# A change to a kernel

A Trainium2 kernel in raw Bass. Each change is traced through the code before it is run; then its result is given, and at the end why.

## The inputs

From the reference program:

~~~python
kernel_name = 'mk_rec_standalone_d1_rec_r8_160dc5'
~~~

The reference program's inputs, by name, type and shape:

~~~text
r_items: int32 [512, 50]
r_inputs: int32 [512, 50]
r_alias_inputs: int32 [512, 50]
L0_rec_item_features: float32 [12501, 128]
L0_rec_adj_row: int32 [150000]
L0_rec_adj_col: int32 [150000]
L0_rec_adj_val: float32 [150000]
L0_rec_emb: float32 [12501, 128]
L0_rec_w_1: float32 [256, 128]
L0_rec_w_2: float32 [128, 1]
L0_rec_glu1_w: float32 [128, 128]
L0_rec_glu1_b: float32 [128]
L0_rec_glu2_w: float32 [128, 128]
~~~

## The kernel

This version passes the check below. Parts that the changes do not touch are left out, as marked.

~~~python
from contextlib import ExitStack
import concourse.bass as bass
from concourse import mybir
ALU = mybir.AluOpType
ACT = mybir.ActivationFunctionType
AX_X = mybir.AxisListType.X
F32 = mybir.dt.float32
BF16 = mybir.dt.bfloat16
I32 = mybir.dt.int32
I16 = mybir.dt.int16
U8 = mybir.dt.uint8
P = 128
W_K = 12.0
EPS = 1e-12
LAYERS = 2
def ge(eng, sem, value):
    if isinstance(value, int) and value <= 0:
        return
    eng.wait_ge(sem, value)
def recommender_program(nc, items, inputs, alias, features, adj_row, adj_col, adj_val, emb,
                        w_1, w_2, glu1_w, glu1_b, glu2_w, out):
    B, L = items.shape
    N, D = emb.shape
    E = adj_row.shape[0]
    BT = B // P
    BUCKET = 256
    NB = -(-N // BUCKET)
    ROWS = NB * BUCKET
    COLS = E // P
    TAIL = E - COLS * P
    C = 8
    CA = 6
    SG = 8
    GR = -(-(COLS + 1) // (C * SG))
    R = 4
    NK = -(-(SG * C * P + NB * (R - 1)) // (R * P))
    LC = NK * R
    GC = SG * C
# ... lines 39 to 41 left out
    BIG = float(2 ** 23)
    KEPT = 7
    LAST = -(-(COLS + 1 - (GR - 1) * GC) // C)
# ... lines 45 to 48 left out
    Q = 4
    ECOLS = (GR * SG + Q) * C
    assert GR % 2 == 1 and C == 8 and NB == 49 and 1 < LAST < SG and SG % Q == 0
    assert SG * C * P + NB * (R - 1) + SKIP * R <= (P - 1) * LC and LC == 2 * (SKIP * R - 2)
# ... lines 53 to 76 stand in the diff
    NG = -(-L // LG)
    NR = 4
# ... lines 79 to 91 stand in the diff
        def sem(name):
            return ctx.enter_context(nc.semaphore(name))
        slots = nc.dram_tensor("sorted_edges", [NT * P // R, 2 * R], F32).ap()
        table1 = nc.dram_tensor("table1", [ROWS, D], F32).ap()
# ... lines 96 to 102 stand in the diff
            at[0] += words
            return v if dt == F32 else v.bitcast(dt)
# ... lines 105 to 116 left out
        iota_c = carve(big, LC * C // 2, BF16).rearrange("p (c t) -> p c t", t=C)
        hot_c = carve(big, Q * LC * C // 2, BF16).rearrange("p (h c t) -> p h c t", h=Q, t=C)
# ... lines 119 to 126 stand in the diff
        begun = carve(ring, NK * P)
        blank = ring[:, at[0] - NK * P:at[0] - NK * P + 2 * NT].rearrange("p (x w) -> p x w", w=2)
        assert 2 * NT <= NK * P + GR * NB
        gofs = carve(ring, GR * NB).rearrange("p (g b) -> p g b", g=GR)
# ... lines 131 to 150 stand in the diff
        ysum = carve(big, 2 * LG * P).rearrange("p (s n) -> p s n", s=2)
# ... lines 152 to 159 left out
        junk = carve(big, D)
# ... lines 161 to 167 stand in the diff
        ident = sb("ident", [P, P])
        ones = sb("ones", [P, P])
# ... lines 170 to 187 stand in the diff
        at[0] = 0
# ... lines 189 to 201 left out
        iota_p = sb("iota_p", [P, P])
# ... lines 203 to 211 stand in the diff
        posf = sb("posf", [P, GC])
# ... lines 213 to 243 left out
        bank = [ctx.enter_context(nc.psum_tensor(f"bank{i}", [P, 512], F32)) for i in range(8)]
# ... lines 245 to 267 left out
        s_ls = sem("s_ls")
# ... lines 269 to 275 stand in the diff
        s_hc = sem("s_hc")
# ... lines 277 to 279 left out
        s_pm = sem("s_pm")
        s_bg = sem("s_bg")
        s_dst = sem("s_dst")
        s_to = sem("s_to")
# ... lines 284 to 286 left out
        s_mtr = sem("s_mtr")
        s_mtc = sem("s_mtc")
        s_mta = sem("s_mta")
        s_meta = sem("s_meta")
        s_meta0 = sem("s_meta0")
# ... lines 292 to 299 stand in the diff
        s_t1w = sem("s_t1w")
# ... lines 301 to 315 left out
        s_gn = sem("s_gn")
# ... lines 317 to 323 stand in the diff
        s_hT = sem("s_hT")
# ... lines 325 to 341 left out
        s_scv = sem("s_scv")
# ... lines 343 to 349 stand in the diff
        FULL, LEFT = N // BUCKET, N % BUCKET
# ... lines 351 to 359 left out
        def _(sp):
# ... lines 361 to 373 left out
            sp.dma_start(big[0:NT - full * P, full * 2 * P:(full + 1) * 2 * P], lines[full * P:NT, :]
                         ).then_inc(s_meta, 16)
# ... lines 376 to 379 left out
            def own_rows(source, first, h):
                for a in range(0, HALF, AT_ONCE):
                    _, starts = nc.values_load_multi_w_load_instructions(
                        own_at[0:1, bass.ds(first + a, AT_ONCE)], engines=[mybir.EngineType.SP],
                        min_val=0, max_val=LINE * (N - 1), skip_runtime_bounds_check_because=HELD)
# ... lines 385 to 398 stand in the diff
                sp.dma_start(big_rows[:, 0:FULL, :], source[0:FULL * BUCKET, :].rearrange("(b p q) d -> p b (q d)", p=P, q=2)
                             ).then_inc(landed, 16)
                sp.dma_start(big_rows[0:LEFT // 2, FULL, :],
                             source[FULL * BUCKET:N - 1, :].rearrange("(p q) d -> p (q d)", q=2)).then_inc(landed, 16)
                sp.dma_start(big_rows[LEFT // 2:LEFT // 2 + 1, FULL, 0:D], source[N - 1:N, :]).then_inc(landed, 16)
            sp.wait_ge(s_fz, 1)
            table_rows(emb, s_eld)
            sp.wait_ge(s_acc[M - 1], PER + 1)
            for r in range(NB // GRP):
                a, b = GRP * r, GRP * (r + 1)
                sp.dma_start(tab[0][:, a:b, :], acc_rows[:, a:b, :]).then_inc(s_t1w, 16)
# ... lines 410 to 427 left out
            for i in range(4):
                sp.wait_ge(s_out[i], 16 * ((total - i + 3) // 4))
        @block.gpsimd
        def _(pool):
            pool.iota(iota_bc[:, :, :], [[1, NB], [0, GC]], base=0, channel_multiplier=0,
                      allow_small_or_imprecise_dtypes=True).then_inc(s_cst, 1)
            pool.memset(onesb[:, :], 1.0).then_inc(s_cst, 1)
            pool.memset(ones[:, :], 1.0).then_inc(s_cst, 1)
            pool.memset(ident[:, :], 0.0).then_inc(s_cst, 1)
            pool.wait_ge(s_cst, 4)
            pool.affine_select(out=ident[:, :], in_=ident[:, :], compare_op=ALU.not_equal, fill=1.0, base=0,
                               pattern=[[-1, P]], channel_multiplier=1).then_inc(s_cst, 1)
# ... lines 440 to 446 stand in the diff
            pool.iota(iota_c[:, :, :], [[1, LC], [0, C]], base=-(LC // 2), channel_multiplier=0,
# ... lines 448 to 468 left out
            def scatter(g, h, blocks=NK, skip=0):
# ... lines 470 to 476 left out
                pool.tensor_tensor(gate[:, 2:3], gate[:, 1:2], gate[:, 1:2], ALU.add).then_inc(s_free, 1)
# ... lines 478 to 483 left out
            pool.memset(block_id_l[0:1, 0:SKIPL], FAR).then_inc(s_lat, 1)
            pool.sem_inc(s_free, 3)
            pool.wait_ge(s_zero, 16)
            with pool.Fori(0, GR // 2) as i:
# ... lines 488 to 510 stand in the diff
                half = bt % 2
                for l in range(L):
                    if l % LG == 0:
# ... lines 514 to 518 left out
                        if bt >= 2:
                            pool.wait_ge(s_wd, L * (bt - 2) + min(L, LG * (k + 1)))
# ... lines 521 to 524 left out
        def _(act):
# ... lines 526 to 535 left out
            act.copy(g1T[:, :], bank[5][:, 0:D]).then_inc(s_wTc, 1)
            act.copy(g2T[:, :], bank[5][:, D:2 * D]).then_inc(s_wTc, 1)
            act.copy(eT[:, :], bank[5][:, 2 * D:2 * D + L]).then_inc(s_wTc, 1)
            act.wait_ge(s_pos, 1)
# ... lines 540 to 546 stand in the diff
                act.wait_ge(s_free, g + 2)
                act.copy(moved[:, h, :, :].rearrange("p c w -> p w c"),
                         group_bank(h)[:, 0:2 * LC].rearrange("p (w c) -> p w c", w=2)).then_inc(s_gev, 1)
            def payloads(g, s, h):
                n, r = SG * g + s, s % Q
                act.wait_ge(s_hc, n + 1)
                act.wait_ge(s_pm, n + 1)
                act.copy(idle[:, r:r + 1], ones[:, 0:1])
                for t in range(CA):
                    if s == 1 and t == C // 4:
                        act.wait_ge(s_pm, SG * g + Q)
# ... lines 558 to 567 left out
                payloads(GR - 1, s, 0)
# ... lines 569 to 592 stand in the diff
                        own_at[1:2, bass.ds(first + a, AT_ONCE)], engines=[mybir.EngineType.Activation],
                        min_val=0, max_val=LINE * (N - 1), skip_runtime_bounds_check_because=HELD)
# ... lines 595 to 607 stand in the diff
            for c in range(2):
# ... lines 609 to 611 left out
            act.wait_ge(s_acc[M - 1], LAYERS * PER + 1)
# ... lines 613 to 669 left out
        def _(dve):
# ... lines 671 to 677 left out
            def link(ins):
                chain[0] += 1
                ins.then_inc(s_v, 1)
                dve.wait_ge(s_v, chain[0])
# ... lines 682 to 696 left out
            for g in range(GR):
                dve.wait_ge(s_h, g + 1)
                dve.tensor_reduce(gcnt[:, g, :], group_bank(g)[:, 0:NB * C].rearrange("p (b t) -> p b t", t=C),
                                  AX_X, ALU.add).then_inc(s_red, 1)
# ... lines 701 to 709 left out
            link(last)
# ... lines 711 to 723 stand in the diff
            link(dve.tensor_tensor(delta[:, :, 0:NB], gofs[:, :, :], lstart[:, 0:GR, 0:NB], ALU.subtract))
# ... lines 725 to 733 stand in the diff
            link(dve.scalar_tensor_tensor(code, bkt, 0.0, code, ALU.is_ge, ALU.mult))
# ... lines 735 to 745 stand in the diff
                dve.tensor_tensor(hot_c[:, r, :, :], row_c.unsqueeze(2).broadcast_to([P, LC, C]),
                                  place_c[:, h, s * C:(s + 1) * C].unsqueeze(1).broadcast_to([P, LC, C]),
                                  ALU.is_equal).then_inc(s_hc, 1)
            def hot_partitions(g, s, h):
                n, r = SG * g + s, s % Q
                dve.wait_ge(s_pm, n + 1)
                dve.tensor_tensor(at_p[:, r, :, :], row_p.unsqueeze(1).broadcast_to([P, C, P]),
                                  place_p[:, h, s * C:(s + 1) * C].unsqueeze(2).broadcast_to([P, C, P]),
                                  ALU.is_equal).then_inc(s_hp, 1)
# ... lines 755 to 795 left out
            def fold(g, step):
                rows = (49, 25, 13, 7, 4, 2, 1)
# ... lines 798 to 899 left out
            for s in range(LAST):
# ... lines 901 to 903 left out
                if s == 0:
# ... lines 905 to 935 stand in the diff
                dve.wait_ge(s_sess, 48)
# ... lines 937 to 955 left out
            def add_embeddings(c):
                dve.wait_ge(s_acc[M - 1], PER + T // M * (c + 1) + 1)
                dve.tensor_tensor(acc[:, bass.ds(2 * D * c, 2 * D)], acc[:, bass.ds(2 * D * c, 2 * D)],
                                  big[:, bass.ds(2 * D * c, 2 * D)], ALU.add).then_inc(s_ea, 1)
            def turns(layer, it, n):
                return it * (2 * T // M) + (PER * layer + n)
            def round_step(layer, c, it, h, last=False):
# ... lines 963 to 969 stand in the diff
                    if layer and u == 0:
                        dve.wait_ge(s_ea, c + 2 if not isinstance(c, int) else min(c, NB) + 2)
                    dve.wait_ge(s_acc[before], turns(layer, it, (s - 1) // M + 1 + (before == M - 1)))
                    add = dve.tensor_tensor(acc[:, bass.ds(off, BUCKET)], acc[:, bass.ds(off, BUCKET)],
# ... lines 974 to 980 stand in the diff
                if layer == 1 and not (isinstance(c, int) and c >= NB):
                    add_embeddings(c)
            dve.sem_inc(s_acc[M - 1], 1)
# ... lines 984 to 1032 left out
            dve.tensor_scalar(ginv2[:, :], ginv[:, :], 1.0 / (LAYERS + 1), None, ALU.mult).then_inc(s_gi, 1)
# ... lines 1034 to 1036 left out
                                bank[5 + g % 2][:, 0:2 * D].rearrange("d (q p) -> d q p", q=2)).then_inc(s_gnc, 1)
            dve.wait_ge(s_cw, 16 * (NB // GRP + 1))
# ... lines 1039 to 1045 stand in the diff
                        dve.wait_ge(s_v, h_at[l - 2])
                        last = dve.scalar_tensor_tensor(hsum[:, l % 4, :], seq[:, bt % 2, l, :],
# ... lines 1048 to 1118 left out
        def _(pe):
# ... lines 1120 to 1135 left out
            for g in range(GR):
                pe.matmul(bank[5][0:NB + 1, g:g + 1], lstart[0:1, g, :], ones[0:1, 0:1], start=True, stop=True)
                last = pe.matmul(bank[5][0:NB + 1, GR + g:GR + g + 1], dstep[0:1, g, :], ones[0:1, 0:1],
# ... lines 1139 to 1150 stand in the diff
                for s in range(SG):
# ... lines 1152 to 1191 left out
            for s in range(LAST):
# ... lines 1193 to 1216 stand in the diff
                    products(layer, c, 0, c)
# ... lines 1218 to 1224 left out
            pe.matmul(bank[4][:, 3 * P:3 * P + D], ident[:, row:row + 1].broadcast_to([P, P]),
                      ring[:, 2 * D * FULL + side * D:2 * D * FULL + (side + 1) * D], start=True, stop=True).then_inc(s_copy, 1)
# ... lines 1227 to 1237 left out
            def rows_in(bt, k):
# ... lines 1239 to 1245 stand in the diff
                last.then_inc(s_x, 1)
# ... lines 1247 to 1321 left out
~~~

## The check

Each version is built for the chip and then run in the instruction-level simulator with its race detector on. The run must end, and the outputs must be finite and agree with the reference within bounds. A version can fail by a data race, a semaphore race, a deadlock, NaN or inf, wrong values, a read of memory that it has not written, or a refusal by the build. The simulator fills memory that was never written with NaN and refuses most reads of bytes that still belong to an earlier tile.

## Change 1, to the kernel above

~~~diff
--- before.py
+++ after.py
@@ -53,24 +53,32 @@
     assert LAST * C * P + NB * (R - 1) + SKIPL * R <= (P - 1) * LCL and LCL == 2 * (SKIPL * R - 2)
     assert (LC - LCL) % (2 * R) == 0 and NKL < NK
     T = 24
-    NT = -(-((E + GR * NB * (R - 1) + NB * (P - 1)) // P) // T) * T
-    NST = NT // T
+    GT = -(-(E + GR * NB * (R - 1)) // P)
+    NT = -(-GT // T) * T
+    GST = NT // T
+    NU = GT + NB - 1
+    NP = -(-NU // T) * T
+    NST = NP // T
     FAR = float(2 ** 20)
     APART = 5
-    assert N + FAR + N < 2 ** 24 and (ROWS + P) <= 2 * L * D
+    assert N + FAR + N < 2 ** 24 and (ROWS + P) <= 2 * L * D and P * NP + P < 2 ** 22
     SR, PR, LEAD = 8, 6, 6
-    PACE, AHEAD = 8, 12
     LINE = 4 * D
     HALF, AT_ONCE = P // 2, 32
-    NOWN = NST - 3
+    NOWN = GST - 2
     M = 4
-    NU = -(-((E + GR * NB * (R - 1) + NB * (P - 1)) // P) // M) * M
+    NU = -(-NU // M) * M
     PER = NU // M
-    assert T % M == 0 and NT - T < NU <= NT
-    def tiles_of(c):
+    RING = 3 * T
+    BEHIND = RING - (NB - 1)
+    GRP4 = 4
+    NGRP = -(-GT // GRP4)
+    RW = 2 * L * D + D
+    assert T % M == 0 and NP - T < NU <= NP and NT - T < GT <= NT - GRP4 and BEHIND > 2 * GRP4
+    def passes_of(c):
         return min(T, NU - T * c) if isinstance(c, int) else T
     OPEN, NORMS = 5, 8
-    assert NST // 2 - 1 == L // 2 and HALF % AT_ONCE == 0 and NST % 2 == 0
+    assert NST // 2 - 1 == L // 2 and HALF % AT_ONCE == 0 and NST % 2 == 0 and NOWN % 6 == 0 and GST >= 8 and NST == NOWN + 4
     assert NT <= N and NST % 2 == 0 and SG % Q == 0 and D == P and 0 < TAIL < P and T % SR == 0 and T % PR == 0 and LEAD <= PR < SR
     LOOP = 2 * min(NST // 2 - 1, L // 2, NB // 2)
     LG = 4
@@ -79,13 +87,18 @@
     NS = -(-N // 512)
     REM = N - (NS - 1) * 512
     assert 2 * NG >= NS
-    TC = [T * (NST * n // 3) for n in range(4)]
+    PC = [NP // 3 * n for n in range(4)]
     HELD = "a column is held between 0 and N - 1, and an unused slot's is its tile's number, below NT <= N; a line has 512 bytes"
     FITS = "a tile's offset is 256 times the buckets that begin at or before it, less one: 0 to ROWS - 256"
     def is_own(j):
         return j % T == T - 1 and 1 <= j // T <= NOWN
-    FED = [sum(1 for j in range(u, NU, 2 * T) if not is_own(j)) for u in range(2 * T)]
-    assert T % 4 == 0 and max(TC[n + 1] - TC[n] for n in range(3)) <= 512
+    def landed_of(layer, gi):
+        c, q = divmod(gi, T // GRP4)
+        whole = [16 * sum(1 for k in range(GST) for j in range(T * k + GRP4 * q, min(T * k + GRP4 * q + GRP4, GT)) if not is_own(j))]
+        return layer * whole[0] + 16 * sum(1 for k in range(c + 1) for j in range(T * k + GRP4 * q, min(T * k + GRP4 * q + GRP4, GT))
+                                           if not is_own(j))
+    assert T % 4 == 0 and NP % 3 == 0 and NP // 3 <= 512 and NP - P * (NP // P) > 0 and P + NB - 1 <= 2 * P
+    HERE = "a pass's tile has its rows in one of RING slots: 0 to RING - 1, times D"
     with ExitStack() as ctx:
         def sb(name, shape, dt=F32):
             return ctx.enter_context(nc.sbuf_tensor(name, shape, dt))
@@ -96,7 +109,7 @@
         combined = nc.dram_tensor("combined", [ROWS + P * APART, D], F32).ap()
         acc = sb("acc", [P, ROWS])
         big = sb("big", [P, ROWS])
-        ring = sb("ring", [P, 2 * L * D])
+        ring = sb("ring", [P, RW])
         at = [0]
         def carve(base, words, dt=F32):
             v = base[:, at[0]:at[0] + words]
@@ -119,8 +132,7 @@
         pairs = carve(big, NB * (GC // 2 + 2) // 2, BF16).rearrange("p (b t) -> p b t", t=GC // 2 + 2)
         assert at[0] <= ROWS
         at[0] = 0
-        tile_iota = carve(ring, NT)
-        tile_ge = carve(ring, NT // 2, BF16)
+        slot_iota = carve(ring, NP)
         tally = ring[:, at[0]:at[0] + NB * GC].bitcast(BF16).rearrange("p (h b t) -> p h b t", h=2, t=GC)
         assert NB * GC <= Q * C * P
         at_p = carve(ring, Q * C * P).rearrange("p (h t n) -> p h t n", h=Q, t=C)
@@ -131,20 +143,24 @@
         delta = carve(ring, GR * (NB + 1)).rearrange("p (g b) -> p g b", g=GR)
         dstep = carve(ring, GR * (NB + 1)).rearrange("p (g b) -> p g b", g=GR)
         hot_b = carve(ring, NB * GC // 2, BF16).rearrange("p (b t) -> p b t", t=GC)
-        assert at[0] <= 2 * L * D
+        assert at[0] <= RW
+        behind = NP + Q * C * P + NK * P
+        tile_ge = ring[0:NB, behind:behind + NP]
+        assert NP <= GR * NB + 2 * GR * (NB + 1)
         sorted_rows = big[:, 0:-(-NT // P) * 2 * P].rearrange("p (m s w) -> p m s w", w=2, s=P)
         at[0] = -(-NT // P) * 2 * P
         own_lines = carve(big, NOWN * HALF * 2)[0:2, :].rearrange("o (k s w) -> o k s w", k=NOWN, w=2)
-        assert at[0] <= ROWS
+        pick = carve(big, -(-NT // P) * 2 * P).rearrange("p (m n) -> p m n", n=2 * P)
+        below = carve(big, NP // 3)
+        assert at[0] <= 2 * D * (N // BUCKET)
         at[0] = 0
-        m_lo = carve(ring, NT)
-        m_val = carve(ring, NT)
+        m_lo = carve(ring, NP)
+        m_val = carve(ring, NP)
         m_col = carve(ring, NT, I32)
-        m_code = ring[:, at[0] + 2 * T * D - NT:at[0] + 2 * T * D].bitcast(I32)
-        assert 2 * T * D - NT >= T * D
-        msg = carve(ring, 2 * T * D).rearrange("p (s d) -> p s d", d=D)
-        onehot = carve(ring, SR * BUCKET).rearrange("p (s r) -> p s r", r=BUCKET)
-        assert at[0] <= 2 * L * D
+        msg_flat = carve(ring, RING * D)
+        msg = msg_flat.rearrange("p (s d) -> p s d", d=D)
+        m_code = ring[:, at[0] - NT:at[0]].bitcast(I32)
+        assert at[0] <= RW and NT <= T * D
         at[0] = 0
         nh1 = carve(big, L * P)
         xT = carve(big, 2 * LG * P).rearrange("p (s n) -> p s n", s=2)
@@ -161,7 +177,7 @@
         rown = carve(big, 8)
         normed = carve(big, NR * 2 * D).rearrange("p (s q d) -> p s q d", s=NR, q=2)
         assert at[0] <= ROWS
-        seq = ring[:, :].rearrange("p (h l d) -> p h l d", h=2, l=L)
+        seq = ring[:, 0:2 * L * D].rearrange("p (h l d) -> p h l d", h=2, l=L)
         stage = sb("stage", [P, 4 * 512 * 2])
         ostage = stage[:, :].rearrange("p (s n) -> p s n", s=4)
         sqj = stage[:, 4 * D:6 * D].rearrange("p (q d) -> p q d", q=2)
@@ -170,18 +186,27 @@
         onesb = sb("onesb", [P, P], BF16)
         lower = sb("lower", [P, P], BF16)
         iota_r = sb("iota_r", [P, BUCKET])
-        iota_bc = sb("iota_bc", [P, NB, GC], BF16)
-        carry = sb("carry", [P, NB, GC // 2 + 2], BF16)
+        shared = sb("shared", [P, NB * (GC + GC // 2 + 2) // 2 + 1])
+        at[0] = 0
+        iota_bc = carve(shared, NB * GC // 2, BF16).rearrange("p (b t) -> p b t", t=GC)
+        carry = carve(shared, NB * (GC // 2 + 2) // 2, BF16).rearrange("p (b t) -> p b t", t=GC // 2 + 2)
+        at[0] = 0
+        onehot = carve(shared, SR * BUCKET).rearrange("p (s r) -> p s r", r=BUCKET)
+        low_i = shared[:, 0:-(-NT // P) * P].bitcast(I32).rearrange("p (m s) -> p m s", s=P)
+        assert at[0] <= NB * (GC + GC // 2 + 2) // 2
         iota_l = sb("iota_l", [P, L])
         gate = sb("gate", [P, 3])
         toti = sb("toti", [P, NB], I32)
         toti2 = sb("toti2", [P, NB], I32)
         tot = sb("tot", [P, NB])
         ginv2 = sb("ginv2", [P, 2 * NB])
-        ntile = sb("ntile", [P, NB])
+        plan = sb("plan", [P, 5, NB])
+        bound = sb("bound", [P, 3, NB])
+        bstep = sb("bstep", [P, 3, NB])
+        coef = sb("coef", [P, 5])
         cum = sb("cum", [P, NB])
         start = sb("start", [P, NB])
-        picked = sb("picked", [P, NB])
+        picked = sb("picked", [P, P])
         at[0] = 0
         counts = [carve(stage, GR * NB, dt).rearrange("p (g b) -> p g b", b=NB) for dt in (F32, I32, F32, F32)]
         gcnt, gpad_i, gpad, gcum = counts
@@ -203,9 +228,12 @@
         moved = sb("moved", [P, 2, LC, 2])
         mlo = sb("mlo", [P, 2 * T])
         mval = sb("mval", [P, 2 * T])
-        cring = sb("cring", [P, 2 * T], I32)
-        startc = sb("startc", [P, 1])
-        tile_off = sb("tile_off", [1, NT], I32)
+        table = sb("table", [P // 2 + 1, NP])
+        tile_off = table[0:1, :].bitcast(I32)
+        slot_f = table[32:33, :]
+        slot_off = slot_f.bitcast(I32)
+        upto = table[64:65, 0:LAYERS * PER].bitcast(I32)
+        assert LAYERS * PER <= NP
         ahead = sb("ahead", [P, NB])
         first = sb("first", [P, NB])
         round_1 = sb("round_1", [P, NB])
@@ -269,7 +297,12 @@
         s_lc = sem("s_lc")
         s_lcc = sem("s_lcc")
         s_tge = sem("s_tge")
-        s_toff = sem("s_toff")
+        s_map = sem("s_map")
+        s_mapv = sem("s_mapv")
+        s_slot = sem("s_slot")
+        s_low = sem("s_low")
+        s_chk = sem("s_chk")
+        s_pv = sem("s_pv")
         s_oh = sem("s_oh")
         s_pre = sem("s_pre")
         s_rk = sem("s_rk")
@@ -292,8 +325,9 @@
         s_mr = sem("s_mr")
         s_mrdy = sem("s_mrdy")
         s_lines = sem("s_lines")
-        s_line = [sem(f"s_line{h}") for h in range(2)]
-        s_g = [sem(f"s_g{u}") for u in range(2 * T)]
+        s_line = [sem(f"s_line{h}") for h in range(3)]
+        s_g = [sem(f"s_g{q}") for q in range(T // GRP4)]
+        s_gd = sem("s_gd")
         s_S = [sem(f"s_S{m}") for m in range(M)]
         s_mm = [sem(f"s_mm{m}") for m in range(M)]
         s_acc = [sem(f"s_acc{m}") for m in range(M)]
@@ -317,7 +351,7 @@
         s_gnT = sem("s_gnT")
         s_gnc = sem("s_gnc")
         s_sid = sem("s_sid")
-        s_sq = s_g[0:2 * NG]
+        s_sq = [sem(f"s_sq{u}") for u in range(2 * NG)]
         s_x = sem("s_x")
         s_xc = sem("s_xc")
         s_hs = sem("s_hs")
@@ -343,7 +377,7 @@
         s_out = [sem(f"s_out{i}") for i in range(4)]
         emb_bytes = emb.rearrange("n d -> (n d)").bitcast(U8)
         table1_bytes = table1.rearrange("n d -> (n d)").bitcast(U8)
-        msg_bytes = [msg[:, (h + 1) * T - 1, :].bitcast(U8) for h in range(2)]
+        msg_bytes = [msg[:, (h + 1) * T - 1, :].bitcast(U8) for h in range(3)]
         block = ctx.enter_context(nc.Block())
         GRP = 7
         assert NB % GRP == 0
@@ -385,14 +419,19 @@
                     for p, begin in enumerate(starts):
                         sp.dma_start(msg_bytes[h][a + p:a + p + 1, :],
                                      source[bass.ds(begin, LINE)].rearrange("(o b) -> o b", o=1)).then_inc(s_line[h], 16)
+            def own_tile(layer, source, r, h):
+                if not (isinstance(r, int) and r < 3):
+                    sp.wait_ge(s_mm[M - 1], r * (T // M) + PER * layer)
+                own_rows(source, r * HALF - HALF, h)
             def own_tiles(layer, source):
                 if layer:
                     sp.wait_ge(s_t1w, 16 * (NB // GRP))
-                own_rows(source, 0, 1)
-                with sp.Fori(1, NST // 2 - 1) as i:
-                    for h in range(2):
-                        sp.wait_ge(s_mm[M - 1], i * (2 * T // M) + (PER * layer + T // M * (h - 1)))
-                        own_rows(source, i * (2 * HALF) + HALF * (h - 1), h)
+                for r in range(1, 3):
+                    own_tile(layer, source, r, r)
+                with sp.Fori(1, NOWN // 3) as i:
+                    for h in range(3):
+                        own_tile(layer, source, 3 * i + h, h)
+                own_tile(layer, source, NOWN, 0)
             sp.wait_ge(s_mrdy, 3)
             own_tiles(0, emb_bytes)
             def table_rows(source, landed):
@@ -440,7 +479,7 @@
             pool.affine_select(out=lower[:, :], in_=onesb[:, :], compare_op=ALU.is_gt, fill=0.0, base=0,
                                pattern=[[1, P]], channel_multiplier=-1).then_inc(s_cst, 1)
             pool.memset(gate[:, :], 0.0).then_inc(s_gate, 1)
-            pool.iota(tile_iota[:, :], [[1, NT]], base=0, channel_multiplier=0,
+            pool.iota(slot_iota[:, :], [[P, NP]], base=0, channel_multiplier=1,
                       allow_small_or_imprecise_dtypes=True).then_inc(s_cst, 1)
             pool.iota(iota_p[:, :], [[1, P]], base=0, channel_multiplier=0,
                       allow_small_or_imprecise_dtypes=True).then_inc(s_cst, 1)
@@ -488,23 +527,33 @@
                 for h in range(2):
                     scatter(2 * i + h, h)
             scatter(GR - 1, 0, NKL, FIRST)
-            def gather_step(layer, source, c, h):
-                pool.wait_ge(s_mr, NST * layer + c + 1)
-                for u in range(tiles_of(c)):
-                    s = h * T + u
-                    if is_own(T * c + u):
+            def group_landed(layer, gi):
+                c, q = divmod(gi, T // GRP4)
+                pool.wait_ge(s_g[q], landed_of(layer, gi))
+                if is_own(T * c + GRP4 * q + GRP4 - 1):
+                    pool.wait_ge(s_line[c % 3], 16 * P)
+                    pool.sem_clear(s_line[c % 3])
+                pool.sem_inc(s_gd, 1)
+            def gather_group(layer, source, gi):
+                if gi >= 2:
+                    group_landed(layer, gi - 2)
+                if gi % 2 == 0 and GRP4 * gi >= RING:
+                    pool.wait_ge(s_mm[M - 1], PER * layer + (GRP4 * gi + 2 * GRP4 - BEHIND) // M)
+                for j in range(GRP4 * gi, min(GRP4 * gi + GRP4, GT)):
+                    if is_own(j):
                         continue
-                    if u % PACE == 0:
-                        done = NU * layer + T * c + u - AHEAD
-                        if done > 0:
-                            pool.wait_ge(s_mm[(done - 1) % M], (done - 1) // M + 1)
-                    pool.indirect_dma_start(msg[:, s, :], None, source,
-                                            bass.IndirectOffsetOnAxis(cring[:, s:s + 1], 0)).then_inc(s_g[s], 16)
+                    pool.indirect_dma_start(msg[:, j % RING, :], None, source,
+                                            bass.IndirectOffsetOnAxis(m_col[:, j:j + 1], 0)).then_inc(s_g[gi % (T // GRP4)], 16)
             for layer, source in enumerate((emb, table1)):
+                pool.wait_ge(s_mrdy, 1)
                 if layer:
                     pool.wait_ge(s_t1w, 16 * (NB // GRP))
-                for c in range(NST):
-                    gather_step(layer, source, c, c % 2)
+                for gi in range(NGRP):
+                    if layer == 0 and gi == T // GRP4:
+                        pool.wait_ge(s_mrdy, 3)
+                    gather_group(layer, source, gi)
+                for gi in range(NGRP - 2, NGRP):
+                    group_landed(layer, gi)
             pool.wait_ge(s_cw, 16 * (NB // GRP + 1))
             pool.wait_ge(s_sid, 1)
             for bt in range(BT):
@@ -540,7 +589,7 @@
             act.copy(posb[:, :], bank[6][:, 0:L]).then_inc(s_posc, 1)
             act.wait_ge(s_cst, 15)
             act.copy(row_p, iota_p[:, :]).then_inc(s_row, 1)
-            act.wait_ge(s_toff, 3)
+            act.wait_ge(s_lcc, 1)
             act.activation(bank[6][:, 0:2 * LC], ones[:, 0:1].broadcast_to([P, 2 * LC]), ACT.Copy, scale=0.0).then_inc(s_az, 1)
             act.activation(bank[7][:, 0:NK], ones[:, 0:1].broadcast_to([P, NK]), ACT.Copy, scale=0.0).then_inc(s_az, 1)
             def evacuate(g, h):
@@ -569,24 +618,23 @@
             act.wait_ge(s_pm, SG * (GR - 1) + LAST + Q)
             evacuate(GR - 1, 0)
             def fetch(layer, c, h):
-                ge(act, s_mm[M - 1], PER * layer + (T // M * (c - 1) if not isinstance(c, int) or c else -(tiles_of(NST - 1) // M)))
+                ge(act, s_mm[M - 1], PER * layer + (T // M * (c - 1) if not isinstance(c, int) or c else -(passes_of(NST - 1) // M)))
                 act.copy(mlo[:, h * T:(h + 1) * T], m_lo[:, bass.ds(c * T, T)])
-                act.copy(mval[:, h * T:(h + 1) * T], m_val[:, bass.ds(c * T, T)])
-                act.copy(cring[:, h * T:(h + 1) * T], m_col[:, bass.ds(c * T, T)]).then_inc(s_mr, 1)
+                act.copy(mval[:, h * T:(h + 1) * T], m_val[:, bass.ds(c * T, T)]).then_inc(s_mr, 1)
             act.wait_ge(s_to, GR + 1)
             act.activation(acc[:, :], ones[:, 0:1].broadcast_to([P, ROWS]), ACT.Copy, scale=0.0).then_inc(s_az, 1)
             act.copy(bank[7][:, 0:BUCKET], iota_r[:, :]).then_inc(s_row, 1)
-            for m in range(-(-NT // P)):
-                w = min(P, NT - P * m)
-                act.wait_ge(s_mtr, m + 1)
-                act.copy(m_val[:, m * P:m * P + w], bank[2 + m % 2][:, 0:w]).then_inc(s_mta, 1)
+            for m in range(-(-NP // P)):
+                w = min(P, NP - P * m)
+                act.wait_ge(s_chk, m + 1)
+                act.copy(m_lo[:, m * P:m * P + w], bank[2 + m % 2][:, 0:w]).then_inc(s_mta, 1)
                 if m == 0:
-                    act.wait_ge(s_mrdy, 1)
+                    act.wait_ge(s_pv, 1)
                     act.wait_ge(s_mta, 1)
                     fetch(0, 0, 0)
-            act.wait_ge(s_mrdy, 2)
-            act.wait_ge(s_mta, -(-NT // P))
-            fetch(0, 1, 1)
+                    fetch(0, 1, 1)
+            act.wait_ge(s_pv, -(-NP // P))
+            act.wait_ge(s_mta, -(-NP // P))
             def own_rows(source, first, h):
                 for a in range(0, HALF, AT_ONCE):
                     _, starts = nc.values_load_multi_w_load_instructions(
@@ -595,13 +643,21 @@
                     for p, begin in enumerate(starts):
                         act.dma_start(msg_bytes[h][HALF + a + p:HALF + a + p + 1, :],
                                       source[bass.ds(begin, LINE)].rearrange("(o b) -> o b", o=1)).then_inc(s_line[h], 16)
+            def round_rows(layer, source, r, k):
+                fetch(layer, r + 1, (k + 1) % 2)
+                own_rows(source, r * HALF - HALF, k % 3)
             def layer_rounds(layer, source):
                 own_rows(source, 0, 1)
-                with act.Fori(1, NST // 2 - 1) as i:
-                    for h in range(2):
-                        fetch(layer, 2 * i + h, h)
-                        own_rows(source, i * (2 * HALF) + HALF * (h - 1), h)
-                for c in range(NST - 2, NST):
+                fetch(layer, 2, 0)
+                own_rows(source, HALF, 2)
+                fetch(layer, 3, 1)
+                for r in range(3, 6):
+                    round_rows(layer, source, r, r)
+                with act.Fori(1, NOWN // 6) as i:
+                    for k in range(6):
+                        round_rows(layer, source, 6 * i + k, k)
+                round_rows(layer, source, NOWN, 0)
+                for c in range(NOWN + 2, NST):
                     fetch(layer, c, c % 2)
             act.wait_ge(s_mrdy, 3)
             layer_rounds(0, emb_bytes)
@@ -711,13 +767,10 @@
             dve.tensor_copy(lstart[:, 0:GR, NB:NB + 1], gcum[:, :, NB - 1:NB])
             link(dve.tensor_tensor(lstart[:, 0:GR, 0:NB], gcum[:, :, :], gpad[:, :, :], ALU.subtract))
             link(dve.tensor_reduce(tot[:, :], gpad[:, :, :].rearrange("p g b -> p b g"), AX_X, ALU.add))
-            link(dve.tensor_scalar(toti[:, :], tot[:, :], float(P - 1), None, ALU.add))
-            link(dve.tensor_single_scalar(toti2[:, :], toti[:, :], P.bit_length() - 1, ALU.arith_shift_right))
-            link(dve.tensor_copy(ntile[:, :], toti2[:, :]))
-            link(dve.tensor_tensor_scan(cum[:, :], ones[:, 0:NB], ntile[:, :], 0.0, ALU.mult, ALU.add))
-            link(dve.tensor_tensor(start[:, :], cum[:, :], ntile[:, :], ALU.subtract))
+            link(dve.tensor_tensor_scan(cum[:, :], ones[:, 0:NB], tot[:, :], 0.0, ALU.mult, ALU.add))
+            link(dve.tensor_tensor(start[:, :], cum[:, :], tot[:, :], ALU.subtract))
             dve.wait_ge(s_zero, 16)
-            link(dve.tensor_scalar(gofs[:, 0, :], start[:, :], float(P), None, ALU.mult))
+            link(dve.tensor_copy(gofs[:, 0, :], start[:, :]))
             for g in range(1, GR):
                 link(dve.tensor_tensor(gofs[:, g, :], gofs[:, g - 1, :], gpad[:, g - 1, :], ALU.add))
             dve.memset(delta[:, :, NB:NB + 1], FAR)
@@ -725,9 +778,6 @@
             link(dve.tensor_scalar(delta[:, :, :], delta[:, :, :], 1.0 / R, None, ALU.mult))
             dve.tensor_copy(dstep[:, :, 0:1], delta[:, :, 0:1])
             dve.tensor_tensor(dstep[:, :, 1:NB + 1], delta[:, :, 1:NB + 1], delta[:, :, 0:NB], ALU.subtract).then_inc(s_ls, 1)
-            link(dve.tensor_tensor_reduce(picked[0:NB, :], start[0:NB, :], ident[0:NB, 0:NB], 1.0, 0.0,
-                                          ALU.mult, ALU.add, startc[0:NB, :]))
-            dve.tensor_scalar(tile_ge[0:NB, :], tile_iota[0:NB, :], startc[0:NB, 0:1], None, ALU.is_ge).then_inc(s_tge, 1)
             link(dve.tensor_single_scalar(bkt_i, e_row, BUCKET - 1, ALU.bitwise_and))
             link(dve.tensor_scalar(col_f, e_col, 0.0, float(N - 1), ALU.max, ALU.min))
             link(dve.scalar_tensor_tensor(code, col_f, float(BUCKET), bkt_i, ALU.mult, ALU.add))
@@ -735,11 +785,6 @@
             dve.wait_ge(s_lc, 1)
             dve.tensor_copy(lscol[:, :], bank[5][0:NB + 1, 0:GR])
             dve.tensor_copy(dscol[:, :], bank[5][0:NB + 1, GR:2 * GR]).then_inc(s_lcc, 1)
-            dve.wait_ge(s_tge, 2)
-            for n in range(3):
-                a, b = TC[n], TC[n + 1]
-                dve.tensor_scalar(tile_off[0:1, a:b], bank[5 + n][0:1, 0:b - a], -1.0, float(BUCKET),
-                                  ALU.add, ALU.mult).then_inc(s_toff, 1)
             def hot_columns(g, s, h):
                 n, r = SG * g + s, s % Q
                 dve.wait_ge(s_val, CA * n + CA)
@@ -905,31 +950,112 @@
                     targets(GR - 2, 1, block_id, NK)
                     begun_buckets(GR - 1, block_at_l, NKL)
             targets(GR - 1, 0, block_id_l, NKL)
-            def decode(a, b, n):
-                dve.wait_ge(s_mtc, n)
-                dve.tensor_single_scalar(m_col[:, a:b], m_code[:, a:b], BUCKET.bit_length() - 1, ALU.arith_shift_right)
-                link(dve.tensor_single_scalar(m_code[:, a:b], m_code[:, a:b], BUCKET - 1, ALU.bitwise_and))
-                dve.tensor_copy(m_lo[:, a:b], m_code[:, a:b]).then_inc(s_mrdy, 1)
+            ft, le, begin, shift = (plan[:, k, :] for k in range(4))
+            some = plan[:, 4, :]
+            link(dve.tensor_copy(toti[:, :], start[:, :]))
+            link(dve.tensor_single_scalar(toti2[:, :], toti[:, :], P.bit_length() - 1, ALU.arith_shift_right))
+            link(dve.tensor_copy(ft, toti2[:, :]))
+            link(dve.tensor_scalar(toti[:, :], cum[:, :], float(P - 1), None, ALU.add))
+            link(dve.tensor_single_scalar(toti2[:, :], toti[:, :], P.bit_length() - 1, ALU.arith_shift_right))
+            link(dve.tensor_copy(le, toti2[:, :]))
+            link(dve.tensor_tensor(le, le, ft, ALU.subtract))
+            link(dve.scalar_tensor_tensor(some, tot[:, :], 0.0, le, ALU.is_gt, ALU.mult))
+            link(dve.tensor_tensor_scan(begin, ones[:, 0:NB], some, 0.0, ALU.mult, ALU.add))
+            link(dve.tensor_tensor(begin, begin, some, ALU.subtract))
+            link(dve.tensor_tensor(shift, ft, begin, ALU.subtract))
+            dve.tensor_copy(bound[:, 2, :], shift)
+            link(dve.scalar_tensor_tensor(bound[:, 0, :], shift, -float(P), start[:, :], ALU.mult, ALU.add))
+            link(dve.scalar_tensor_tensor(bound[:, 1, :], shift, -float(P), cum[:, :], ALU.mult, ALU.add))
+            link(dve.tensor_scalar(bound[:, 0:2, :], bound[:, 0:2, :], 1.0 / R, None, ALU.mult))
+            dve.tensor_copy(bstep[:, :, 0:1], bound[:, :, 0:1])
+            link(dve.tensor_tensor(bstep[:, :, 1:NB], bound[:, :, 1:NB], bound[:, :, 0:NB - 1], ALU.subtract))
+            for k in range(3):
+                link(dve.tensor_tensor_reduce(picked[0:NB, 0:NB], bstep[0:NB, k, :], ident[0:NB, 0:NB], 1.0, 0.0,
+                                              ALU.mult, ALU.add, coef[0:NB, k:k + 1]))
+            link(dve.tensor_tensor_reduce(picked[0:NB, 0:NB], begin[0:NB, :], ident[0:NB, 0:NB], 1.0, 0.0,
+                                          ALU.mult, ALU.add, coef[0:NB, 3:4]))
+            link(dve.tensor_tensor_reduce(picked[:, :], iota_p[:, :], ident[:, :], 1.0, 0.0,
+                                          ALU.mult, ALU.add, coef[:, 4:5]))
+            link(dve.tensor_scalar(coef[0:NB, 3:4], coef[0:NB, 3:4], float(P), coef[0:NB, 4:5], ALU.mult, ALU.add))
+            dve.tensor_scalar(tile_ge, slot_iota[0:NB, :], coef[0:NB, 3:4], None, ALU.is_ge).then_inc(s_tge, 1)
+            dve.wait_ge(s_pm, SG * (GR - 1) + LAST + Q)
+            for n in range(3):
+                a, b = PC[n], PC[n + 1]
+                dve.wait_ge(s_map, n + 1)
+                dve.scalar_tensor_tensor(m_val[:, a:b], bank[n][:, 0:b - a], float(R), slot_iota[:, a:b],
+                                         ALU.mult, ALU.is_le).then_inc(s_mapv, 1)
+            for n in range(3):
+                a, b = PC[n], PC[n + 1]
+                dve.wait_ge(s_map, n + 4)
+                ins = dve.scalar_tensor_tensor(below[:, 0:b - a], bank[(3, 5, 6)[n]][:, 0:b - a], float(R), slot_iota[:, a:b],
+                                               ALU.mult, ALU.is_gt)
+                ins.then_inc(s_mapv, 1)
+                dve.wait_ge(s_mapv, n + 4)
+                link(dve.tensor_tensor(m_val[:, a:b], m_val[:, a:b], below[:, 0:b - a], ALU.mult))
+            for n in range(3):
+                a, b = PC[n], PC[n + 1]
+                dve.wait_ge(s_map, n + 7)
+                dve.scalar_tensor_tensor(slot_iota[:, a:b], bank[n][:, 0:b - a], float(P), slot_iota[:, a:b],
+                                         ALU.mult, ALU.add).then_inc(s_mapv, 1)
+            dve.wait_ge(s_mapv, 9)
+            link(dve.tensor_scalar(coef[:, 4:5], coef[:, 4:5], float(P + 1), None, ALU.mult))
             for m in range(-(-NT // P)):
+                a, b = P * m, min(P * m + 2 * P, NP)
+                last = dve.tensor_scalar(pick[:, m, 0:b - a], slot_iota[:, a:b], -float(P * P * m), coef[:, 4:5],
+                                         ALU.add, ALU.is_equal)
+            link(last)
+            def low_rows(a, b, w):
+                rows = sorted_rows[0:w, a:b, :, 0]
+                link(dve.tensor_copy(low_i[0:w, a:b, :], rows))
+                link(dve.tensor_single_scalar(low_i[0:w, a:b, :], low_i[0:w, a:b, :], BUCKET - 1, ALU.bitwise_and))
+                return dve.tensor_copy(rows, low_i[0:w, a:b, :])
+            def code_columns(m):
                 w = min(P, NT - P * m)
                 dve.wait_ge(s_mtr, m + 1)
-                dve.tensor_copy(m_code[:, m * P:m * P + w], bank[m % 2][:, 0:w]).then_inc(s_mtc, 1)
-                if m == 0:
-                    decode(0, T, 1)
-            decode(T, NT, -(-NT // P))
+                return dve.tensor_copy(m_code[:, m * P:m * P + w], bank[m % 2][:, 0:w])
+            def valid_weights(m):
+                w = min(P, NP - P * m)
+                dve.wait_ge(s_chk, m + 1)
+                dve.tensor_tensor(m_val[:, m * P:m * P + w], bank[5 + m % 2][:, 0:w], m_val[:, m * P:m * P + w],
+                                  ALU.mult).then_inc(s_pv, 1)
+            code_columns(0).then_inc(s_mtc, 1)
+            dve.wait_ge(s_mtc, 1)
+            dve.tensor_single_scalar(m_col[:, 0:T], m_code[:, 0:T], BUCKET.bit_length() - 1, ALU.arith_shift_right).then_inc(s_mrdy, 1)
+            cap = float(P * (GT - 1))
+            link(dve.tensor_scalar(slot_f, slot_iota[32:33, :], -32.0, cap, ALU.add, ALU.min))
+            link(dve.tensor_scalar(slot_f, slot_f, -float(P * (RING - 1) // 2), 1.0 / (P * RING), ALU.add, ALU.mult))
+            link(dve.tensor_scalar(slot_f, slot_f, BIG, None, ALU.add))
+            link(dve.tensor_scalar(slot_f, slot_f, BIG, -float(P * RING), ALU.subtract, ALU.mult))
+            link(dve.scalar_tensor_tensor(slot_f, slot_iota[32:33, :], cap + 32.0, slot_f, ALU.min, ALU.add))
+            link(dve.tensor_scalar(slot_off, slot_f, -32.0, None, ALU.add))
+            each = slot_iota[64:65, :].rearrange("p (n m) -> p n m", m=M)[:, 0:PER, M - 1]
+            link(dve.tensor_scalar(upto[:, 0:PER], each, -64.0, cap, ALU.add, ALU.min))
+            link(dve.tensor_single_scalar(upto[:, 0:PER], upto[:, 0:PER], (P * GRP4).bit_length() - 1, ALU.arith_shift_right))
+            link(dve.tensor_scalar(upto[:, PER:2 * PER], upto[:, 0:PER], float(NGRP + 1), None, ALU.add))
+            link(dve.tensor_scalar(upto[:, 0:PER], upto[:, 0:PER], 1.0, None, ALU.add))
+            for n in range(3):
+                a, b = PC[n], PC[n + 1]
+                dve.wait_ge(s_map, n + 10)
+                last = dve.tensor_scalar(tile_off[0:1, a:b], bank[(3, 5, 6)[n]][0:1, 0:b - a], -1.0, float(BUCKET),
+                                         ALU.add, ALU.mult)
+            last.then_inc(s_slot, 1)
+            low_rows(0, 1, P).then_inc(s_low, 1)
+            for m in range(1, -(-NT // P)):
+                code_columns(m).then_inc(s_mtc, 1)
+            dve.wait_ge(s_mtc, -(-NT // P))
+            dve.tensor_single_scalar(m_col[:, T:NT], m_code[:, T:NT], BUCKET.bit_length() - 1, ALU.arith_shift_right).then_inc(s_mrdy, 1)
+            low_rows(1, NT // P, P).then_inc(s_low, 1)
+            low_rows(NT // P, NT // P + 1, NT % P).then_inc(s_low, 1)
+            for m in range(-(-NP // P)):
+                valid_weights(m)
             dve.memset(big_rows[:, FULL, :], 0.0).then_inc(s_fz, 1)
             dve.wait_ge(s_lines, 32)
             link(dve.tensor_copy(own_at.rearrange("o (k s) -> o k s", k=NOWN), own_lines[:, :, :, 0]))
             link(dve.tensor_single_scalar(own_at, own_at, BUCKET.bit_length() - 1, ALU.arith_shift_right))
             dve.tensor_single_scalar(own_at, own_at, LINE.bit_length() - 1, ALU.logical_shift_left).then_inc(s_mrdy, 1)
             def one_hot(layer, it, u):
-                if u % T < T - 1:
-                    dve.wait_ge(s_g[u], 16 * (FED[u] * layer + it + 1))
-                elif isinstance(it, int) and not is_own(2 * T * it + u):
-                    dve.wait_ge(s_g[u], 16 * (FED[u] * layer + (FED[u] if it else 1)))
-                else:
-                    dve.wait_ge(s_line[u // T], 16 * P)
-                    dve.sem_clear(s_line[u // T])
+                if u % T == 0:
+                    dve.wait_ge(s_mr, it * 2 + (NST * layer + u // T + 1))
                 dve.tensor_scalar(onehot[:, u % SR, :], bank[7][:, 0:BUCKET], mlo[:, u:u + 1], mval[:, u:u + 1],
                                   ALU.is_equal, ALU.mult).then_inc(s_S[u % M], 1)
             def session_inputs():
@@ -963,7 +1089,7 @@
                 _, offs = nc.values_load_multi_w_load_instructions(
                     tile_off[:, bass.ds(c * T, T)], engines=[mybir.EngineType.DVE],
                     min_val=0, max_val=ROWS - BUCKET, skip_runtime_bounds_check_because=FITS)
-                for u in range(tiles_of(c)):
+                for u in range(passes_of(c)):
                     s = h * T + u
                     before = (s - 1) % M
                     off = offs[u]
@@ -974,7 +1100,7 @@
                                             bank[u % PR][:, 0:BUCKET], ALU.add)
                     add._wait_ge(s_mm[s % M], dve.lower_val(turns(layer, it, s // M + 1)))
                     add.then_inc(s_acc[s % M], 1)
-                    if not last or u + LEAD < tiles_of(c):
+                    if not last or u + LEAD < passes_of(c):
                         one_hot(layer, it + (1 if h == 1 and u + LEAD >= T else 0), (h * T + u + LEAD) % (2 * T))
                 if layer == 0 and not (isinstance(c, int) and c >= L):
                     session_rows(c, v1)
@@ -1039,7 +1165,7 @@
             def read_in(bt, k):
                 if bt >= BT or k == NG:
                     return
-                dve.wait_ge(s_sq[bt % 2 * NG + k], 16 * (LAYERS * FED[bt % 2 * NG + k] + min(LG, L - LG * k) * (bt // 2 + 1)))
+                dve.wait_ge(s_sq[bt % 2 * NG + k], 16 * min(LG, L - LG * k) * (bt // 2 + 1))
                 dve.wait_ge(s_v, chain[0])
                 for l in range(LG * k, min(L, LG * k + LG)):
                     if l >= 2:
@@ -1139,12 +1265,6 @@
                                  start=True, stop=True)
             last.then_inc(s_lc, 1)
             pe.wait_ge(s_lcc, 1)
-            pe.wait_ge(s_tge, 1)
-            for n in range(3):
-                a, b = TC[n], TC[n + 1]
-                last = pe.matmul(bank[5 + n][0:1, 0:b - a], onesb[0:NB, 0:1], tile_ge[0:NB, a:b], start=True, stop=True)
-            last.then_inc(s_tge, 1)
-            pe.wait_ge(s_toff, 3)
             def edges_before(g, hot):
                 if hot is hot_b:
                     pe.wait_ge(s_oh, g - KEPT + 1)
@@ -1193,24 +1313,64 @@
                 permute(GR - 1, s, 0, LAST)
                 if s == 0:
                     bucket_steps(GR - 1, NKL)
-            pe.wait_ge(s_meta0, 16)
-            for m in range(-(-NT // P)):
-                if m == 1:
-                    pe.wait_ge(s_meta, 32)
+            pe.wait_ge(s_tge, 1)
+            pe.wait_ge(s_to, GR + 1)
+            for k in range(4):
+                for n in range(3):
+                    a, b = PC[n], PC[n + 1]
+                    if k >= 2:
+                        pe.wait_ge(s_mapv, 3 * (k - 2) + n + 1)
+                    if k < 3:
+                        ins = pe.matmul(bank[(n, (3, 5, 6)[n])[k % 2]][:, 0:b - a], coef[0:NB, k:k + 1].broadcast_to([NB, P]),
+                                        tile_ge[:, a:b], start=True, stop=True)
+                    else:
+                        ins = pe.matmul(bank[(3, 5, 6)[n]][0:1, 0:b - a], ones[0:NB, 0:1], tile_ge[:, a:b], start=True, stop=True)
+                    ins.then_inc(s_map, 1)
+            def turned(m):
                 w = min(P, NT - P * m)
                 ge(pe, s_mtc, m - 1)
+                pe.transpose(bank[m % 2][:, 0:w], sorted_rows[0:w, m, :, 0], ident[0:w, 0:w]).then_inc(s_mtr, 1)
+            def pass_chunk(m):
+                w = min(P, NP - P * m)
+                h = min(P, NT - P * m)
                 ge(pe, s_mta, m - 1)
+                ge(pe, s_pv, m - 1)
                 for q in range(2):
-                    last = pe.transpose(bank[2 * q + m % 2][:, 0:w], sorted_rows[0:w, m, :, q], ident[0:w, 0:w])
-                last.then_inc(s_mtr, 1)
-            pe.wait_ge(s_mtc, -(-NT // P))
-            pe.wait_ge(s_mta, -(-NT // P))
+                    last = pe.matmul(bank[2 + m % 2 + 3 * q][:, 0:w], sorted_rows[0:h, m, :, q], pick[0:h, m, 0:w],
+                                     start=True, stop=(m == 0))
+                    if m:
+                        last = pe.matmul(bank[2 + m % 2 + 3 * q][:, 0:w], sorted_rows[:, m - 1, :, q], pick[:, m - 1, P:P + w],
+                                         start=False, stop=True)
+                last.then_inc(s_chk, 1)
+            pe.wait_ge(s_mapv, 9)
+            pe.wait_ge(s_meta0, 16)
+            turned(0)
+            pe.wait_ge(s_slot, 1)
+            pe.wait_ge(s_low, 1)
+            pass_chunk(0)
+            pe.wait_ge(s_meta, 32)
+            for m in range(1, -(-NT // P)):
+                turned(m)
+            pe.wait_ge(s_low, 3)
+            for m in range(1, -(-NP // P)):
+                pass_chunk(m)
+            pe.wait_ge(s_mta, -(-NP // P))
+            pe.wait_ge(s_pv, -(-NP // P))
             def products(layer, c, it, h):
-                for u in range(tiles_of(c)):
+                n = passes_of(c)
+                _, offs = nc.values_load_multi_w_load_instructions(
+                    slot_off[:, bass.ds(c * T, T)], engines=[mybir.EngineType.PE],
+                    min_val=0, max_val=(RING - 1) * D, skip_runtime_bounds_check_because=HERE)
+                _, need = nc.values_load_multi_w_load_instructions(
+                    upto[:, bass.ds(c * (T // M) + PER * layer, n // M)], engines=[mybir.EngineType.PE],
+                    min_val=1, max_val=LAYERS * NGRP)
+                for u in range(n):
+                    if u % M == 0:
+                        pe.wait_ge(s_gd, need[u // M])
                     pe.wait_ge(s_S[u % M], it * (2 * T // M) + (PER * layer + (T * h + u) // M + 1))
                     for q in range(2):
                         last = pe.matmul(bank[u % PR][:, q * D:(q + 1) * D], onehot[:, u % SR, q * P:(q + 1) * P],
-                                         msg[:, h * T + u, :], start=True, stop=True)
+                                         msg_flat[:, bass.ds(offs[u], D)], start=True, stop=True)
                     last.then_inc(s_mm[u % M], 1)
             for layer in range(LAYERS):
                 for c in range(2):
@@ -1239,7 +1399,7 @@
                 if bt >= BT:
                     return
                 m, w = NG * bt + k, min(LG, L - LG * k)
-                pe.wait_ge(s_sq[bt % 2 * NG + k], 16 * (LAYERS * FED[bt % 2 * NG + k] + w * (bt // 2 + 1)))
+                pe.wait_ge(s_sq[bt % 2 * NG + k], 16 * w * (bt // 2 + 1))
                 ge(pe, s_xc, m if bt else m - 1)
                 for j in range(w):
                     last = pe.transpose(in_bank(bt, k, 0)[:, j * P:(j + 1) * P], seq[:, bt % 2, LG * k + j, :], ident[:, :])
~~~

### Trace

1. The hunks in diff order.
 - Constants: GT, NT, NU, NP, RING, BEHIND, GRP4, NGRP, RW; FED goes, `landed_of` comes.
 - Carves: ring becomes RW words; slot_iota, tile_ge, pick, below, msg (72 slots), m_code; onehot, low_i, iota_bc and carry share `shared`; plan, bound, bstep, coef, table are added.
 - Semaphores: s_toff out; s_map, s_mapv, s_slot, s_low, s_chk, s_pv, s_gd in; s_line 3, s_g 6, s_sq its own.
 - SP: own tiles in three slots. Pool: groups of 4 gathers, s_gd. ACT: fetch without cring, m_lo from banks 2 and 3.
 - DVE: planning of passes, slot_off, upto, tile_off, low_rows, one_hot on s_mr.
 - PE: map matmuls, pass_chunk, products with register slot offsets.

2. Sizes. `(ROWS + P) <= 2 * L * D` with ROWS = 49·256 = 12544 needs L ≥ 50. L = 50 gives NST = 52, NP = 1248, NOWN = 48, GST = 50, NT = 1200, which fits the new asserts. GT lies in 1177..1196, so E is near 150000 and GR = 19. With E = 150000, GT = 1194, NU = 1244, PER = 311 and NGRP = 299. RING = 72 and BEHIND = 24.

3. Space. RW = 12928. m_lo 1248 + m_val 1248 + m_col 1200 + msg 9216 = 12912, which fits. big: 2560 + 6144 + 2560 + 416 = 11680 ≤ 12288. Net SBUF growth is about 2.6 KB; the full sum depends on left-out allocations. The semaphore count falls.

4. Is slot_iota overwritten by m_lo (same words 0..1247) while still read? ACT writes m_lo after s_chk 1. PE's `pass_chunk(0)` waits `s_slot` 1, and DVE increments that after `slot_f` and `upto` have read slot_iota. Closed by `pe.wait_ge(s_slot, 1)`.

5. Is tile_ge (ring 7520..8767, msg slots 29..39) overwritten by gathers while PE reads it? Groups 0..5 fill slots 0..23 (words 3696..6767). Group 6 waits `s_mrdy` 3, after the last s_map wait. Closed. m_code (words 11712..12911, slots 62..71) is read last before s_mrdy 2, so it closes too.

6. Reuse of a slot by Pool. At gi = 18 the wait is s_mm[3] ≥ (72 + 8 − 24)/4 = 14, so 56 passes are done. Groups 18 and 19 replace tiles 0..7; tile 7 is used by pass 55 at the latest. At gi = 100: passes 0..383 done, tiles 328..335 replaced, last pass 383. Closed, provided PE reads tile t in slot t % 72.

7. Own tiles. r = 3 replaces tile 23, last pass 71; SP waits 3·6 = 18 counts, 72 passes. ACT's `fetch(layer, r + 1, ...)` waits the same. s_line is cleared by Pool before its `pool.sem_inc(s_gd, 1)`, and pass 71 needs a tile ≥ 23 and so that s_gd count. The clear is ordered before the next increments, again provided PE waits as planned. r = 48 uses half 1 for fetch 49 and slot 0: consistent.

8. Deadlock? Pass p uses a tile ≤ p, in group p//4 at most. Landing group gi needs group gi+2 issued, which needs at most 4gi − 8 passes. No cycle. s_gd reaches 299 per layer; upto's largest value is 298 + 300 = 598 = LAYERS·NGRP. Closed.

9. Is `upto` right? Partition 64 of slot_iota holds 128·tile + 64; less 64, capped at 128·1193, shifted by 9 gives tile // 4, plus 1. For pass 3 with tile ≤ 3 the need is 1. Correct.

10. Is `slot_off` right? On partition 32, with t the pass's tile:
 - `slot_iota[32:33, :], -32.0, cap, ALU.add, ALU.min` gives 128t.
 - `-float(P * (RING - 1) // 2), 1.0 / (P * RING)` gives (128t − 4544)/9216 = (t − 35.5)/72.
 - `dve.tensor_scalar(slot_f, slot_f, BIG, None, ALU.add)` is stored as fp32, to round to a whole number.
 - `BIG, -float(P * RING), ALU.subtract, ALU.mult` takes −9216 times that.
 For t = 72: 0.507 + 2^23 lies above 2^23, spacing 1, so it rounds to 2^23 + 1 and the result is slot 0. Good. For t = 71: 0.493 rounds to 0, slot 71. Good.

11. What of t < 36, where the quotient is negative? `BIG = float(2 ** 23)`. Below 2^23 fp32 spacing is 0.5, not 1. For t = 0 the sum is 8388607.507, stored as 8388607.5. Subtracting BIG gives −0.5, times −9216 gives +4608. The last two lines add 32 and take 32 off: slot_off = 4608, which is slot 36, not 0. For t = 17: −0.257 also goes to −0.5, giving slot 53. For t = 18: −0.243 rounds to 0 and is correct. So tiles 0..17 of each layer are read from slots 36..53. The VectorE page of the Trainium skill gives FP32 compute internally, and each step here is written to an fp32 buffer, so nothing restores the lost rounding.

12. What does the first pass then do? PE waits `pe.wait_ge(s_gd, need[0])` with need 1: group 0 has landed. It then reads `msg_flat[:, bass.ds(offs[u], D)]` at word 4608 of msg, ring 8304..8431. That region last held tile_ge, so it is written and finite. Slot 36 is filled by tile 36, in group 9.

13. Is that read ordered with the gather of group 9? Group 9 is below the `GRP4 * gi >= RING` threshold (gi ≥ 18), so Pool does not wait on s_mm. It waits only for earlier gathers to land, s_mrdy and m_col. PE waits s_gd ≥ 1, while group 9 is signalled by s_gd ≥ 10. Neither side orders the other, so the DMA write into slot 36 and PE's read of it are free. Likewise tile 11 reads slot 47, which SP and ACT fill for own tile r = 1 with no s_mm wait. The offset is within max_val 9088, so no bound refuses it.

14. Remaining places. Onehot slot reuse: slot (u+6)%8 was used by u−2, done before the add's s_mm wait. low_i under onehot: the last low_rows is followed by s_low 3 → s_chk waits on DVE. Map banks: n = 0..2 and 3, 5, 6, each reuse by the map matmuls behind s_mapv. Whether PE has registers for 24 offsets and 6 needs cannot be told; the Trainium skill does not say.

15. Weighing. Most of the ring accounting closes. The slot arithmetic fails on every schedule for tiles 0..17: it sends PE to slots whose gathers nothing orders with the read. The unordered access is met at the first products, before any output can be compared, so the forecast is a data race on msg; wrong values would follow otherwise.

Verdict before the run: it fails with a data race (chance of passing: 5 in 100).

### Result

The version failed with a data race.

~~~text
RaceCondition: Single-core race (core 0)
WRITE(ring) without proper synchronization with prior op READ(ring) which is PE instruction #1897, but this WRITE is only synchronized with PE instructions through #1895. The current op is SDMA packets on SWDGE queue 0 (qPoolDynamic) engines 0,1,2,3,4,5,6,7,8,9,10,11,12,13,14,15 (#349 on engine 0).
Prior Instruction I-28998 :  PE Matmult out=[dt.float32@bank0_set+128:[[512, 128], [1, 128]]] in=[dt.float32@ring_set:R[PE_tmp_28995][[12928, 128], [1, 128]], dt.float32@shared_set+128:[[2402, 128], [1, 128]]] start_tensor_calc=True stop_tensor_calc=True tile_size=(128, 128) tile_position=(0, 0)  update:S[s_mm0]++1
Current Instruction I-3053 :  PL DMACopy out=[dt.float32@ring_set+8304:[[12928, 128], [1, 128]]] in=[dt.float32@in_L0_rec_emb_set:[[128, 12501], [1, 128]], dt.int32@ring_set+2532:[[12928, 128], [1, 1]], R[Pool_last_index_3051]] queue=qPoolDynamic mode=Copy oob_is_err=True cce_op=AluOpType.bypass single_packet=False ant_dge_precooked=False  update:S[s_g3]+=16
~~~

## Trying a fix

Step 11 found it. `ring_set+8304` is 3696 + 36·128, slot 36; `ring_set+2532` is `m_col` column 36, so #349 belongs to tile 36, and `s_g3` to group 9. PE #1897 read there for tile 0. Rounding at `BIG` must stay exact below zero.

~~~diff
--- before.py
+++ after.py
@@ -1025,6 +1025,6 @@
             link(dve.tensor_scalar(slot_f, slot_iota[32:33, :], -32.0, cap, ALU.add, ALU.min))
             link(dve.tensor_scalar(slot_f, slot_f, -float(P * (RING - 1) // 2), 1.0 / (P * RING), ALU.add, ALU.mult))
-            link(dve.tensor_scalar(slot_f, slot_f, BIG, None, ALU.add))
-            link(dve.tensor_scalar(slot_f, slot_f, BIG, -float(P * RING), ALU.subtract, ALU.mult))
+            link(dve.tensor_scalar(slot_f, slot_f, 1.5 * BIG, None, ALU.add))
+            link(dve.tensor_scalar(slot_f, slot_f, 1.5 * BIG, -float(P * RING), ALU.subtract, ALU.mult))
             link(dve.scalar_tensor_tensor(slot_f, slot_iota[32:33, :], cap + 32.0, slot_f, ALU.min, ALU.add))
             link(dve.tensor_scalar(slot_off, slot_f, -32.0, None, ALU.add))
~~~

At 1.5 · 2^23 the fp32 spacing is 1 on both sides, so quotients from -0.493 to about 16.1 all round to t // 72, never at a tie, and tile 0 gets slot 0. PE then reads only slots whose group `s_gd` has counted. No space, count or instruction is added. The risk left is a second fault that the early race hid: the pass plan, own tiles or slot reuse, parts of which rest on left-out lines. Chance of passing: 76 in 100.

The patched version passed the check.

The run confirms the slot numbers and that no second fault shows in the simulator; it was not run on a chip. The patch cures the fault: tiles 0 to 17 now get slots 0 to 17, and no wait is added. It gives up nothing of the change. No other printed line rounds through `BIG`; any use of it in left-out lines stays unchecked.

## Why change 1 failed

The deciding rule is fp32 spacing applied to the code's own constants: 1 from 2^23 to 2^24, 0.5 just below. A sum that is to round to the nearest whole number whatever its fraction must therefore stay in that range. The sums of tiles 18 to 35 also fell below 2^23 and came out right only because their quotients lie within a quarter of zero.

Before the change `products` read `msg[:, h * T + u, :]`, a slot fixed when the kernel was built, and `one_hot` waited for the semaphore of that same slot before PE was released. Address and wait could not part. The change computes the address in `slot_off` and the wait in `upto`, so a wrong slot leaves the wait correct but for other bytes. A chip would read the wrong rows too (not run).

The trace in hindsight. Steps 10 and 11 decided it, and steps 12 and 13 named the very pair, PE's first product against the gather of tile 36. Recounted, steps 8 and 12 each hold a false clause that does not touch the verdict. Step 8 says that landing group gi needs group gi+2 issued, but `gather_group` calls `group_landed(layer, gi - 2)` before its `s_mm` wait and its gathers, so only group gi+1 must be issued, which needs at most 4gi − 12 passes; there is still no cycle. Step 12 says that ring 8304..8431 last held tile_ge, but tile_ge covers only partitions 0 to 48; the other partitions held gofs there, likely also written and finite. In step 7 tile 23 is no own tile (`1 <= j // T`), so the order of the `s_line` clear first matters in layer 0 at r = 4, with tile 47 and pass 95. Step 2's E near 150000 was inferred. Steps 3 and 14 left the full space sum and the PE registers open; the patched version, which differs in two arithmetic lines only, builds and passes, which settles both, and it bears out the ring reuse and the absence of deadlock in steps 6 to 8. The wrong values named in step 15 have the same cause, and the patched version does not have them.

To carry over. When a kernel rounds by adding 2^23 in fp32, evaluate the smallest operand: if it can be negative the sum lands where spacing is 0.5 and halves survive. When the result is an address, follow the wrong address to the writer of those bytes.
